# Image-text transformer with quantised feed-forward and top-one mixture of experts

A Trainium2 kernel in raw Bass, and a series of changes to it. Each change is traced through the code, then its result is given.

The kernel runs five instruction streams, one per engine, on hand-placed SBUF regions and eight PSUM banks, the streams ordered against each other only by semaphores. Image patches and text tokens become feature columns in hT; attention, a feed-forward block over eight groups of four images, and a second attention follow, most stages alternating two buffers by parity. A router then gives each of 2176 tokens a row in a table sorted by expert, padded to tiles of 128 rows. gp scatters the rows into xs, the 24 tiles pass through pe, act and dve with weights picked by `tei`, and sp stores each result tile into ys. At the end gp gathers rows of ys back through posu, dve adds them to tm and sp writes the output.

## The inputs

The reference program's inputs, by name, type and shape:

~~~text
x: float32 [32, 96, 96, 3]
x_txt: int32 [32, 32]
L0_tok_W_proj: float32 [256, 768]
L0_tok_b_proj: float32 [256]
L0_tok_pos_emb: float32 [36, 256]
L0_txt_weights: float32 [1026, 256]
L0_attn_ln_gamma: float32 [256]
L0_attn_ln_beta: float32 [256]
L0_attn_Wq: float32 [32, 32]
L0_attn_bq: float32 [32]
L0_attn_Wk: float32 [32, 32]
L0_attn_bk: float32 [32]
L0_attn_Wv: float32 [32, 32]
L0_attn_bv: float32 [32]
L0_attn_Wp: float32 [32, 32]
L0_attn_u_bias: float32 [8, 32]
L0_attn_v_bias: float32 [8, 32]
L0_attn_Wo: float32 [256, 256]
L0_attn_bo: float32 [256]
L0_ffn_w1: float32 [1024, 256]
L0_ffn_conv_w: float32 [1024, 1, 3]
L0_ffn_conv_b: float32 [1024]
L0_ffn_w2: float32 [256, 1024]
L1_attn_qkv_w: float32 [48, 256]
L1_attn_qkv_b: float32 [48]
L1_attn_proj_w: float32 [256, 256]
L1_attn_proj_b: float32 [256]
L1_ffn_Wr: float32 [8, 256]
L1_ffn_br: float32 [8]
L1_ffn_W1: float32 [8, 1024, 256]
L1_ffn_b1: float32 [8, 1024]
L1_ffn_W2: float32 [8, 256, 1024]
L1_ffn_b2: float32 [8, 256]
~~~

## The kernel

This version passes the check below. Parts that the changes do not touch are left out, as marked.

~~~python
import numpy as np
import concourse.bass as bass
from concourse import mybir
from contextlib import ExitStack
F32 = mybir.dt.float32
BF16 = mybir.dt.bfloat16
I32 = mybir.dt.int32
U32 = mybir.dt.uint32
ALU = mybir.AluOpType
ACT = mybir.ActivationFunctionType
AX = mybir.AxisListType
RED = bass.bass_isa.ReduceOp
P = 128
B, S_IMG, S_TXT = 32, 36, 32
S = S_IMG + S_TXT
NTOK = B * S
D = 256
C = D // P
TILES = NTOK // P
PAIRS = TILES // 2
LN_STEPS = PAIRS + 1
HALF = 6
PARTS = ((0, 2 * HALF), (2 * HALF, TILES))
PATCH = 768
KP = PATCH // P
EG = 4
EGN = B // EG * S_IMG
NTXT = B * S_TXT
TAB = S_TXT + 2
H, DH = 8, 32
HC = H // C
DEEP = 4
LAG = 5
SP1 = S + 1
FF = 1024
FJ = FF // P
GB = 4
GN = GB * S
GROUPS = B // GB
HS = 16
NREP = 16
E = 8
MAX_TILES = (NTOK + E * (P - 1)) // P
DOWN_AFTER = 4
EPS = 1e-5
MAGIC = 1.5 * 2.0 ** 23
PSUM_W = 512
WE = C * FF + FJ * D
W_EARLY = 4
DIAG_SLOT, RAW_SLOT = 4, 5
INVERT_AT = 5
ROUND_AT = 2
LARGEST_AT = 0
OUT_AT = 7
DOWN_AT = 4
PE_CHUNKS = (0, 2, 3, 4, 6)
PE_BANKS = (2, 3, 2, 3, 2)
UP_BANKS = (0, 1, 6, 7)
AHEAD = 3
TAPS_LAG = 2
SILU_LAG = 2
def wait(e, sem, v):
    if isinstance(v, int) and v <= 0:
        return
    e.wait_ge(sem, v)
def program(nc, a, out):
    ctx = ExitStack()
    with ctx:
        def sb(name, shape, dt=F32):
            return ctx.enter_context(nc.sbuf_tensor(name, shape, dt))
        def sem(name):
            return ctx.enter_context(nc.semaphore(name))
        moe_w = sb("moe_w", [P, E * WE])
        hT_t = sb("hT", [P, C * NTOK])
        yT_t = sb("yT", [P, C * NTOK])
        tm_t = sb("tm", [P, TILES * D])
        hT = hT_t[:, :].rearrange("p (c n) -> p c n", c=C)
        yT = yT_t[:, :].rearrange("p (c n) -> p c n", c=C)
        tm = tm_t[:, :].rearrange("p (t d) -> p t d", t=TILES)
        class Region:
            def __init__(self, tensor, at, end):
                self.tensor, self.at, self.end = tensor, at, end
            def take(self, shape, dt=F32, parts=P):
                n = int(np.prod(shape))
                words = n // 2 if dt == BF16 else n
                v = self.tensor[0:parts, self.at:self.at + words]
                self.at += words
                assert self.at <= self.end, (self.at, self.end)
                if dt != F32:
                    v = v.bitcast(dt)
                if len(shape) == 2:
                    v = v.rearrange("p (a b) -> p a b", a=shape[0])
                if len(shape) == 3:
                    v = v.rearrange("p (a b c) -> p a b c", a=shape[0], b=shape[1])
                return v
        def last_experts():
            return Region(moe_w, (E - 2) * WE, E * WE)
# ... lines 98 to 129 left out
        padv = r.take([NTXT], parts=TAB)
        r = Region(yT_t, 0, C * NTOK)
        tok_i = r.take([NTXT], I32, TAB)
        tokf = r.take([NTXT], parts=TAB)
        gidx = r.take([NTXT], parts=TAB)
# ... lines 135 to 177 left out
        uu = [r.take([GB, S + 2]) for _ in range(len(UP_BANKS))]
        tt = {j: r.take([GB, S]) for j in range(FJ) if j not in PE_CHUNKS}
        am = [r.take([GN]) for _ in range(2)]
        r = Region(moe_w, DIAG_SLOT * WE, (DIAG_SLOT + 1) * WE)
# ... lines 182 to 184 left out
        fo = [r.take([C, GN]) for _ in range(2)]
        ziT = yT_t[:, 0:NTOK].bitcast(BF16).rearrange("p (c n) -> p c n", c=C)
        rsb = yT_t[:, NTOK:2 * NTOK]
        wqkv = sb("wqkv", [P, C * 3 * HS])
        wqkv_v = wqkv[:, :].rearrange("p (c n) -> p c n", c=C)
# ... lines 190 to 207 left out
        z3 = hT_t[:, :].rearrange("p (t d) -> p t d", t=TILES)
        r = Region(yT_t, 0, C * NTOK)
        zTs = [r.take([C, 2 * P]) for _ in range(2)]
        oh = r.take([TILES, E])
        ohb = r.take([TILES, E], BF16)
        rt = r.take([TILES, E])
        rcol = r.take([TILES])
        rev = r.take([E])
        thr = r.take([E, TILES])
        cmp_ = r.take([E, TILES])
        cntp = r.take([E])
        cntb = r.take([E], BF16)
        nt = r.take([E])
        tend = r.take([E])
        tst = r.take([E])
        it24 = r.take([MAX_TILES, E])
        te = r.take([MAX_TILES])
        triu = r.take([P], BF16)
        onesb = r.take([P], BF16)
        posu = sb("posu", [P, TILES], U32)
        tei = sb("tei", [1, MAX_TILES], I32)
        used = sb("used", [1, 2], I32)
        zeros = Region(moe_w, RAW_SLOT * WE, (RAW_SLOT + 1) * WE).take([MAX_TILES // 3 * D])
        b2 = wi
        b1 = sb("b1", [P, E * FJ])
        r = Region(yT_t, 0, C * NTOK)
        xt = [r.take([D]) for _ in range(2)]
        xT = [r.take([D]) for _ in range(2)]
        h1 = r.take([FF])
        hTm = r.take([FJ, P])
        ysb = [r.take([D]) for _ in range(2)]
        b1s = [r.take([FJ]) for _ in range(2)]
        GATH = 6
        fg = z3
        ps = ctx.enter_context(nc.psum_tensor("ps", [P, 8, PSUM_W], F32))
        scr = [nc.dram_tensor(f"shift{i}", [H, S * SP1], F32, kind="Internal").ap() for i in range(2)]
        xs = nc.dram_tensor("sorted_rows", [MAX_TILES * P, D], F32, kind="Internal").ap()
        ys = nc.dram_tensor("sorted_out", [MAX_TILES * P, D], F32, kind="Internal").ap()
        (pool_past, sync_past, ld_emb, ld_txt, ld_ln, ld_at, ld_w12, ld_ff, ld_a1, ld_pj, ld_rt, ld_b2, ld_pe, ld_moe, ld_moe5, ld_moe467,
         consts, iotas, txt_step, posb_ok, emb_mm, emb_out, txt_mm, txt_out,
         ln_staged, ln_tokps, ln_tok, ln_bn, ln_ba, ln_mv, ln_ve, ln_rstd, ln_z, ln_zT, ln_out,
         q_z, q_amax, q_step, q_inv, q_mul, q_diag, q_bps,
         wq_abs, wq_sum, wq_mean, wq_inv, wq_a, wq_b, wq_done, pj_done) = [sem(n) for n in (
# ... lines 251 to 264 left out
        (a1_y, a1_qps, a1_kps, a1_q, a1_k, a1_vps, a1_v, a1_wps, a1_w, a1_ops, a1_o, a1_pps, a1_res) = [
            sem(n) for n in (
                "a1_y a1_qps a1_kps a1_q a1_k a1_vps a1_v a1_wps a1_w a1_ops a1_o a1_pps a1_res").split()]
        (z_kept, rt_c, rt_lgps, rt_lg, rt_step, rt_cntps, rt_pos, rt_te, rt_pps, rt_cb, sc_zero, sc_rows,
         mo_b1, mo_xTps, mo_xT, mo_h1ps, mo_h1a, mo_h1b, mo_hTps, mo_hTa, mo_hTb, mo_yps, mo_y,
         fin_add, fin_out, st_zero) = [
            sem(n) for n in (
                "z_kept rt_c rt_lgps rt_lg rt_step rt_cntps rt_pos rt_te rt_pps rt_cb sc_zero sc_rows "
                "mo_b1 mo_xTps mo_xT mo_h1ps mo_h1a mo_h1b mo_hTps mo_hTa mo_hTb mo_yps mo_y "
                "fin_add fin_out st_zero").split()]
        ld_patch = [sem(f"ld_patch{i}") for i in range(EG)]
        at_out = [sem(f"at_out{i}") for i in range(2)]
        at_in = [sem(f"at_in{i}") for i in range(2)]
        mo_xin = [sem(f"mo_xin{i}") for i in range(2)]
        mo_yout = [sem(f"mo_yout{i}") for i in range(2)]
        fin_in = [sem(f"fin_in{i}") for i in range(GATH)]
        block = ctx.enter_context(nc.Block())
        def tokps(par):
            return ps[:, par, :]
        def zTps(par):
            return ps[:, 2 + par, :]
        def pairs_then_last(e, step, last):
            step(0, 0, 2)
            step(1, 1, 2)
            with e.Fori(1, PAIRS // 2) as i:
                step(2 * i, 0, 2)
                step(2 * i + 1, 1, 2)
            last(PAIRS, 0, 1)
        def on_pe(g, j):
            return g * len(PE_CHUNKS) + sum(c <= j for c in PE_CHUNKS)
        def on_dve(g, j):
            return g * (FJ - len(PE_CHUNKS)) + sum(c <= j for c in range(FJ) if c not in PE_CHUNKS)
        def batches(e, part, order):
            def step(i, q):
                for name, lag in order:
                    b, turn = DEEP * i + q - lag, (DEEP // 2) * i + (q - lag) // 2
                    if not isinstance(b, int) or 0 <= b < B:
                        part[name](b, (q - lag) % DEEP, turn)
            for s in range(2 * DEEP):
                step(s // DEEP, s % DEEP)
            with e.Fori(2, B // DEEP) as i:
                for q in range(DEEP):
                    step(i, q)
# ... lines 308 to 310 left out
        def _(sp):
# ... lines 312 to 326 left out
            for t, n in ((wqkv, "wqkv"), (bq1, "bq1"), (bk1, "bk1"), (bv1, "bv1"), (pjb, "pjb")):
                sp.dma_start(t[:, :], a[n]).then_inc(ld_a1, 16)
            for t, n in ((wr, "wr"), (br, "br"), (b1, "b1")):
                sp.dma_start(t[:, :], a[n]).then_inc(ld_rt, 16)
            for e in range(W_EARLY):
                sp.dma_start(moe_w[:, e * WE:(e + 1) * WE], a["moe_w"][:, e]).then_inc(ld_moe, 16)
            def scores_back(b, q, turn):
                par = q % 2
                wait(sp, at_s, b - 1)
                sp.sem_inc(sync_past, 1)
                sp.wait_ge(at_out[par], 16 * turn + 16)
                sp.dma_start(poss[par].rearrange("p a (h c) -> p (a h) c", c=S),
                             scr[par][:, S:S + S * S].rearrange("h (i c) -> i h c", c=S)).then_inc(at_in[par], 16)
            def scores_out(b, q, turn):
                par = q % 2
                wait(sp, at_in[par], 16 * turn)
                sp.sem_inc(sync_past, 1)
                sp.wait_ge(at_posp, b + 1)
                sp.dma_start(scr[par].rearrange("h (i c) -> i h c", c=SP1),
                             posp[par].rearrange("p a (h c) -> p (a h) c", c=SP1)).then_inc(at_out[par], 16)
            batches(sp, {"back": scores_back, "out": scores_out}, [("back", 2), ("out", 1)])
            sp.wait_ge(st_zero, 1)
            for n in range(3):
                k = MAX_TILES // 3 * P
                for rows in (xs, ys):
                    sp.dma_start(rows[n * k:(n + 1) * k, :].rearrange("(p t) d -> p (t d)", p=P),
                                 zeros).then_inc(sc_zero, 16)
            sp.wait_ge(sc_zero, 96)
            sp.dma_start(pj_raw, a["pj"]).then_inc(ld_pj, 16)
            sp.wait_ge(pj_done, 1)
            sp.dma_start(moe_w[:, RAW_SLOT * WE:(RAW_SLOT + 1) * WE], a["moe_w"][:, RAW_SLOT]).then_inc(ld_moe5, 16)
            sp.wait_ge(ff_res, GROUPS)
            for e in (DIAG_SLOT, *range(RAW_SLOT + 1, E)):
                sp.dma_start(moe_w[:, e * WE:(e + 1) * WE], a["moe_w"][:, e]).then_inc(ld_moe467, 16)
            sp.dma_start(b2[:, :], a["b2"]).then_inc(ld_b2, 16)
            def rows_in(i, par):
                wait(sp, mo_xTps, i - 1)
                sp.dma_start(xt[par], xs[bass.ds(i * P, P), :]).then_inc(mo_xin[par], 16)
            def rows_out(i, par):
                sp.wait_ge(mo_y, i + 1)
                sp.dma_start(ys[bass.ds(i * P, P), :], ysb[par]).then_inc(mo_yout[par], 16)
            sp.wait_ge(sc_rows, 16 * TILES)
            rows_in(0, 0)
            rows_in(1, 1)
            with sp.Fori(0, MAX_TILES // 2 - 1) as i:
                for par in range(2):
                    rows_in(2 * i + 2 + par, par)
                    rows_out(2 * i + par, par)
            rows_out(MAX_TILES - 2, 0)
            rows_out(MAX_TILES - 1, 1)
            for t in range(TILES):
                sp.wait_ge(fin_add, t + 1)
                sp.dma_start(out[t * P:(t + 1) * P, :], tm[:, t]).then_inc(fin_out, 16)
            sp.wait_ge(fin_out, 16 * TILES)
        @block.gpsimd
        def _(gp):
# ... lines 383 to 403 left out
            gp.tensor_copy(identb[:, :], ident[:, :]).then_inc(consts, 1)
            def past(gp):
                gp.sem_inc(pool_past, 1)
            def ln_rstd_all(k):
                for part, (lo, hi) in enumerate(PARTS):
# ... lines 409 to 413 left out
                    else:
                        gp.tensor_scalar(ve[:, lo:hi], var[:, lo:hi], EPS, None, ALU.add).then_inc(ln_ve, 1)
                    gp.wait_ge(ln_ve, n)
                    gp.tensor_tensor(rstd[:, lo:hi], ve[:, lo:hi], neg_half[:, lo:hi], ALU.pow).then_inc(ln_rstd, 1)
# ... lines 418 to 420 left out
            def y_slice(b, q, turn):
                wait(gp, at_vps, b - 3)
                gp.tensor_copy(yst[q], yT[:, :, bass.ds(b * S, S)]).then_inc(at_y, 1)
            def weight_sums(b, q, turn):
                if isinstance(b, int) and b == 2:
                    for n in range(2):
                        gp.wait_ge(wq_abs, n + 1)
                        gp.partition_all_reduce(wsum[:, 2 + n:3 + n], w1m[:, n:n + 1], P,
                                                RED.add).then_inc(wq_sum, 1)
            def subtract_max(b, q, turn):
                gp.wait_ge(at_mx, b + 1)
                gp.tensor_tensor(sx[q % 2], sx[q % 2], mx[q % 2].unsqueeze(2).to_broadcast([S, H, S]),
                                 ALU.subtract).then_inc(at_sub, 1)
# ... lines 434 to 436 left out
            gp.wait_ge(wq_done, 2)
            gp.memset(zeros, 0.0).then_inc(st_zero, 1)
            gp.wait_ge(ld_ff, 32)
            gp.wait_ge(at_pbd, 2)
            for n, j in enumerate(PE_CHUNKS):
                for k in range(3):
                    ins = gp.tensor_scalar(diag[:, n, k], ident[:, :], convw[:, 3 * j + k:3 * j + k + 1], None,
                                           ALU.mult)
            ins.then_inc(ff_diag, 1)
            ln_rstd_all(1)
            def step_diagonal(u, par, n):
                wait(gp, q_bps, u - 1)
                past(gp)
                for m in range(n):
                    ins = gp.tensor_tensor(stage[par][:, m * P:(m + 1) * P], ident[:, :],
# ... lines 452 to 459 left out
            def quantise(g, par):
                gp.wait_ge(ff_am, g + 1)
                wait(gp, ff_fo, g - 1)
                past(gp)
                gp.partition_all_reduce(mr[par], am[par], P, RED.absmax).then_inc(ff_red, 1)
                gp.wait_ge(ff_red, g + 1)
                past(gp)
                gp.tensor_scalar(mr[par], mr[par], EPS, 1.0 / 127.0, ALU.max, ALU.mult).then_inc(ff_mr, 1)
                if isinstance(g, int) and g == GROUPS - 1:
                    return
                gp.wait_ge(ff_mi, g + 1)
                gp.tensor_tensor(sv[par], sv[par], mi[par].unsqueeze(1).to_broadcast([P, FJ, GN]),
                                 ALU.mult).then_inc(ff_mul, 1)
            def ff_add(g, par):
                gp.wait_ge(ff_fo, g + 1)
                gp.tensor_tensor(hT[:, :, bass.ds(g * GN, GN)], hT[:, :, bass.ds(g * GN, GN)], fo[par],
                                 ALU.add).then_inc(ff_res, 1)
                gp.wait_ge(ff_res, g + 1)
                gp.sem_inc(ff_fo_free, 1)
            gp.sem_inc(ff_fo_free, 2)
            quantise(0, 0)
            def two_groups(i):
                quantise(2 * i + 1, 1)
                ff_add(2 * i, 0)
                quantise(2 * i + 2, 0)
                ff_add(2 * i + 1, 1)
            two_groups(0)
            with gp.Fori(1, GROUPS // 2 - 1) as i:
                two_groups(i)
            quantise(GROUPS - 1, 1)
            ff_add(GROUPS - 2, 0)
            ff_add(GROUPS - 1, 1)
            ln_rstd_all(2)
            ln_rstd_all(3)
            gp.wait_ge(rt_lg, LN_STEPS)
            gp.iota(rev, [[-1, E]], base=E, channel_multiplier=0,
                    allow_small_or_imprecise_dtypes=True).then_inc(rt_c, 1)
            gp.iota(thr, [[0, E], [P, TILES]], base=0, channel_multiplier=0,
                    allow_small_or_imprecise_dtypes=True).then_inc(rt_c, 1)
            gp.iota(it24, [[1, MAX_TILES], [0, E]], base=0, channel_multiplier=0,
                    allow_small_or_imprecise_dtypes=True).then_inc(rt_c, 1)
            gp.memset(onesb, 1.0).then_inc(rt_c, 1)
            gp.wait_ge(rt_c, 4)
            gp.affine_select(out=triu, in_=onesb, compare_op=ALU.is_gt, fill=0.0, base=0,
                             pattern=[[1, P]], channel_multiplier=-1).then_inc(rt_c, 1)
            gp.wait_ge(rt_pos, 1)
            gp.wait_ge(z_kept, LN_STEPS)
            gp.wait_ge(sc_zero, 96)
            for t in range(TILES):
                gp.indirect_dma_start(xs, bass.IndirectOffsetOnAxis(ap=posu[:, t:t + 1], axis=0),
                                      z3[:, t], None).then_inc(sc_rows, 16)
            gp.wait_ge(rt_te, 1)
            gp.wait_ge(sc_rows, 16 * TILES)
            counts = [gp.value_load(used[0:1, par:par + 1], min_val=8 * (NTOK // P), max_val=8 * MAX_TILES)
                      for par in range(2)]
            for par in range(2):
                gp.wait_ge(mo_yout[par], counts[par])
            past(gp)
            for t in range(TILES):
                wait(gp, fin_in[t % GATH], 16 * (t // GATH))
                gp.indirect_dma_start(fg[:, t], None, ys,
                                      bass.IndirectOffsetOnAxis(ap=posu[:, t:t + 1], axis=0)
                                      ).then_inc(fin_in[t % GATH], 16)
        @block.scalar
        def _(act):
            act.dma_start(tok_i, a["x_txt"]).then_inc(ld_txt, 16)
            act.dma_start(tab, a["table"]).then_inc(ld_emb, 16)
            act.dma_start(wp_bd, a["wp"]).then_inc(ld_pe, 16)
            act.dma_start(pe_bd, a["pe_bd"]).then_inc(ld_pe, 16)
            for m in range(4):
                c, half = m // 2, m % 2
                act.wait_ge(txt_mm, m + 1)
                dst = hT[:, c].rearrange("p (b s) -> p b s", s=S)[:, half * B // 2:(half + 1) * B // 2, S_IMG:S]
                act.activation(dst, ps[:, 4 + m, 0:PSUM_W].rearrange("p (b s) -> p b s", s=S_TXT),
                               ACT.Copy).then_inc(txt_out, 1)
            for c in range(C):
                act.wait_ge(at_pbps, c + 1)
                act.activation(pbd[:, c], ps[:, 4 + c, 0:HC * SP1], ACT.Copy).then_inc(at_pbd, 1)
            def evac_tok(k):
                def step(u, par, n):
                    g = k * LN_STEPS + u
                    act.wait_ge(ln_tokps, g + 1)
                    act.activation(tm_t[:, bass.ds(u * 2 * D, n * D)], tokps(par)[:, 0:n * D],
                                   ACT.Copy).then_inc(ln_tok, 1)
                pairs_then_last(act, step, step)
# ... lines 545 to 575 left out
            def exps(b, q, turn):
                act.wait_ge(at_sub, b + 1)
                wait(act, at_pTps, b - 1)
                act.activation(pr[q % 2], sx[q % 2], ACT.Exp, scale=1.0 / D ** 0.5).then_inc(at_p, 1)
            def evac_v(b, q, turn):
                act.wait_ge(at_vps, b + 1)
                wait(act, at_ctxps, b - 1)
                act.activation(vaug[q % 2][:, :, 0:DH], ps[0:S, 1, 0:D].rearrange("p (h d) -> p h d", h=H),
                               ACT.Copy).then_inc(at_v, 1)
            def evac_ctxT(b, q, turn):
                act.wait_ge(at_ctxTps, b + 1)
                wait(act, at_wops, b)
                act.activation(ctxT, ps[:, 0, 0:C * S].rearrange("p (c n) -> p c n", c=C), ACT.Identity,
                               bias=bv0[:, 0:1]).then_inc(at_ctxT, 1)
            def evac_pT(b, q, turn):
                act.wait_ge(at_pTps, b + 1)
                wait(act, at_ctxps, b)
                act.activation(prT.rearrange("p (a h) c -> p a (h c)", a=C), ps[0:S, 6:8, 0:HC * S],
                               ACT.Copy).then_inc(at_pT, 1)
            def evac_pos(b, q, turn):
                act.wait_ge(at_posps, b + 1)
                wait(act, at_out[q % 2], 16 * turn)
                act.activation(posp[q % 2], ps[0:S, 2:4, 0:HC * SP1], ACT.Copy).then_inc(at_posp, 1)
# ... lines 599 to 603 left out
            def tap_mid(g, j):
                act.wait_ge(ff_u, g * FJ + j + 1)
                wait(act, ff_s, (g - 1) * FJ + j + 1)
                act.activation(tt[j], uu[j % 4][:, :, 1:S + 1], ACT.Identity, bias=convb[:, j:j + 1],
                               scale=convw[:, 3 * j + 1:3 * j + 2]).then_inc(ff_t1, 1)
# ... lines 609 to 620 left out
            def ff_group(g, gpar):
                for j in range(FJ + SILU_LAG):
                    if j < FJ and j not in PE_CHUNKS:
                        tap_mid(g, j)
                    if j >= SILU_LAG:
                        silu(g, gpar, j - SILU_LAG)
            act.wait_ge(ld_ff, 32)
            ff_group(0, 0)
            ff_group(1, 1)
            with act.Fori(1, GROUPS // 2) as i:
                ff_group(2 * i, 0)
                ff_group(2 * i + 1, 1)
            evac_tok(2)
            evac_zT(2)
            def evac_q7(g, par):
                act.wait_ge(a1_qps, g + 1)
                wait(act, a1_wps, g - 1)
                act.activation(q7[par], ps[0:HS, 0, 0:GN], ACT.Identity, bias=bq1[:, 0:1]).then_inc(a1_q, 1)
            def evac_k7(g, par):
                act.wait_ge(a1_kps, g + 1)
                act.activation(k7[par], ps[0:HS, 1, 0:GN], ACT.Identity, bias=bk1[:, 0:1]).then_inc(a1_k, 1)
            def evac_o7(g, par):
                act.wait_ge(a1_ops, g + 1)
                act.activation(o7[par], ps[0:HS, 4, 0:GN], ACT.Copy).then_inc(a1_o, 1)
# ... lines 645 to 649 left out
            evac_k7(1, 1)
            with act.Fori(1, GROUPS // 2) as i:
                for par in range(2):
                    evac_q7(2 * i + par, par)
# ... lines 654 to 658 left out
            def evac_x(i, par):
                act.wait_ge(mo_xTps, i + 1)
                wait(act, mo_h1ps, i - 1)
                act.activation(xT[par], ps[:, 6 + par, 0:D], ACT.Copy).then_inc(mo_xT, 1)
            def evac_h(i, par):
                act.wait_ge(mo_h1ps, i + 1)
                wait(act, mo_hTps, i)
                act.activation(h1[:, 0:PSUM_W], ps[:, 0, :], ACT.Copy).then_inc(mo_h1a, 1)
            def relu_a(i, par):
                act.wait_ge(mo_hTps, i + 1)
                act.wait_ge(mo_b1, i + 1)
                for j in range(FJ // 2):
                    ins = act.activation(hTm[:, j], ps[:, 2, j * P:(j + 1) * P], ACT.Relu,
                                         bias=b1s[par][:, j:j + 1])
                ins.then_inc(mo_hTa, 1)
            def expert_step(i, par, more=True):
                evac_h(i, par)
                if more:
                    evac_x(i + 1, 1 - par)
                relu_a(i, par)
            evac_x(0, 0)
            expert_step(0, 0)
            expert_step(1, 1)
            with act.Fori(1, MAX_TILES // 2 - 1) as i:
                expert_step(2 * i, 0)
                expert_step(2 * i + 1, 1)
            expert_step(MAX_TILES - 2, 0)
            expert_step(MAX_TILES - 1, 1, more=False)
        @block.vector
        def _(dve):
            n = [0]
            def step(ins):
                n[0] += 1
                ins.then_inc(txt_step, 1)
            def after_step():
                dve.wait_ge(txt_step, n[0])
# ... lines 695 to 698 left out
            step(dve.scalar_tensor_tensor(sepv, tokf, 4.0, gidx, ALU.is_equal, ALU.mult))
            step(dve.tensor_scalar(padv, gidx, 1.0, None, ALU.add))
            after_step()
            step(dve.tensor_tensor(sepv, sepv, base, ALU.max))
# ... lines 703 to 727 left out
            def ternary_part(b, q, turn):
# ... lines 729 to 743 left out
                elif b == 3:
                    dve.wait_ge(wq_inv, 1)
                    for n, raw in enumerate((w1raw, w2raw)):
                        dve.tensor_scalar(raw, raw, wsum[:, n:n + 1], MAGIC, ALU.mult, ALU.add).then_inc(wq_a, 1)
                elif b in (4, 5):
                    dve.wait_ge(wq_a, n + 1)
                    dve.tensor_scalar(raw, raw, -MAGIC, -1.0, ALU.add, ALU.max).then_inc(wq_b, 1)
                elif b in (6, 7):
                    dve.wait_ge(wq_b, n + 1)
                    dve.tensor_scalar(wi_n, raw, 1.0, None, ALU.min).then_inc(wq_done, 1)
            def stage_in(k, u, par, n):
                g = k * LN_STEPS + u
                wait(dve, ln_tokps, g - 1)
                dve.tensor_copy(stage[par][:, 0:n * D].rearrange("p (c n) -> p c n", c=C),
                                hT[:, :, bass.ds(u * 2 * P, n * P)]).then_inc(ln_staged, 1)
# ... lines 759 to 765 left out
            def moments(k, part):
# ... lines 767 to 774 left out
                dve.scalar_tensor_tensor(m[:, 3], m[:, 1], 0.25, m[:, 1], ALU.mult, ALU.mult)
                dve.tensor_scalar(mean[:, lo:hi], m[:, 2], 0.5, None, ALU.mult).then_inc(ln_ba, 1)
                dve.wait_ge(ln_ba, n + 2)
                dve.scalar_tensor_tensor(var[:, lo:hi], m[:, 0], 1.0 / D, m[:, 3], ALU.mult,
# ... lines 779 to 821 left out
            dve.tensor_scalar(bqu[:, :], bqu[:, :], wsum[:, 0:1], None, ALU.add)
            dve.tensor_scalar(bqv[:, :], bqv[:, :], wsum[:, 0:1], None, ALU.add).then_inc(at_bias, 1)
            dve.wait_ge(at_bias, 1)
            def norm_ctx(b, q, turn):
# ... lines 826 to 869 left out
            def z_tiles(i, n):
                for m in range(n):
                    t = 4 * i + m
                    x = tm_t[:, bass.ds(t * D, D)]
                    dve.tensor_scalar(x, x, mean[:, bass.ds(t, 1)], rstd[:, bass.ds(t, 1)],
                                      ALU.subtract, ALU.mult).then_inc(q_z, 1)
# ... lines 876 to 887 left out
            def quant_step(u, par, n):
                g = LN_STEPS + u
                for m in range(n):
                    t = 2 * u + m
                    x = tm_t[:, bass.ds(t * D, D)]
                    ins = dve.tensor_scalar(x, x, qinv[:, bass.ds(t, 1)], MAGIC, ALU.mult, ALU.add)
                ins.then_inc(q_mul, 1)
                wait(dve, ln_zT, g - 1)
                dve.wait_ge(q_mul, u + 1)
                dve.tensor_scalar(zb[par][:, 0:n * D], tm_t[:, bass.ds(u * 2 * D, n * D)], -MAGIC, None,
                                  ALU.add).then_inc(ln_z, 1)
            dve.wait_ge(ln_tokps, 2 * LN_STEPS)
# ... lines 900 to 918 left out
            def largest(g, gpar):
                dve.wait_ge(ff_s, (g + 1) * FJ)
                dve.tensor_reduce(am[gpar], sv[gpar].rearrange("p j n -> p n j"), AX.X, ALU.max,
                                  apply_absolute_value=True).then_inc(ff_am, 1)
            def invert(g, gpar):
                dve.wait_ge(ff_mr, g + 1)
                dve.reciprocal(mi[gpar], mr[gpar]).then_inc(ff_mi, 1)
            def round_si(g, gpar):
                dve.wait_ge(ff_mul, g + 1)
                wait(dve, ff_ops, g)
                dve.tensor_scalar(si, sv[gpar], MAGIC, -MAGIC, ALU.add, ALU.add).then_inc(ff_si, 1)
            def ff_out(g, gpar):
                dve.wait_ge(ff_ops, g + 1)
# ... lines 932 to 936 left out
            def ff_group(g, gpar):
                for j in range(FJ + TAPS_LAG):
                    if j < FJ:
                        dequant(g, j)
                    if TAPS_LAG <= j and j - TAPS_LAG not in PE_CHUNKS:
                        taps(g, j - TAPS_LAG)
                    if j == ROUND_AT and (not isinstance(g, int) or g > 1):
                        round_si(g - 2, gpar)
                    if j == LARGEST_AT and (not isinstance(g, int) or g > 0):
                        largest(g - 1, 1 - gpar)
                    if j == OUT_AT and (not isinstance(g, int) or g > 1):
                        ff_out(g - 2, gpar)
                    if j == INVERT_AT and (not isinstance(g, int) or g > 0):
                        invert(g - 1, 1 - gpar)
            dve.wait_ge(ln_out, 2 * LN_STEPS)
            dve.wait_ge(ff_pad, len(UP_BANKS))
            for g in range(4):
                ff_group(g, g % 2)
            with dve.Fori(2, GROUPS // 2) as i:
                ff_group(2 * i, 0)
                ff_group(2 * i + 1, 1)
            def pair_in(*us):
                for u in us:
                    stage_in(2, u, u % 2, 2 if u < PAIRS else 1)
            def pair_stats(*us):
                for u in us:
                    stats(2, u, u % 2, 2 if u < PAIRS else 1)
# ... lines 964 to 994 left out
            def y_group(g, par):
                dve.tensor_copy(y7[par], yT[:, :, bass.ds(g * GN, GN)]).then_inc(a1_y, 1)
            def evac_v7(g, par):
                dve.wait_ge(a1_vps, g + 1)
                wait(dve, a1_ops, g - 1)
                dve.tensor_tensor(v7[par], ps[0:S, 2, 0:GB * HS].rearrange("p (b d) -> p b d", b=GB),
                                  bv1[:, :].unsqueeze(1).to_broadcast([S, GB, HS]), ALU.add).then_inc(a1_v, 1)
            def mask7(g, par):
                dve.wait_ge(a1_wps, g + 1)
                dve.tensor_tensor(w7[par], ps[0:S, 3, 0:GN].rearrange("p (b n) -> p b n", b=GB),
                                  cmask[:, :].unsqueeze(1).to_broadcast([S, GB, S]), ALU.mult).then_inc(a1_w, 1)
# ... lines 1006 to 1012 left out
            def step7(s, par, more=True):
                mask7(s - 1, 1 - par)
                evac_v7(s, par)
                if more:
                    y_group(s + 1, 1 - par)
                add7(s - 1, 1 - par)
# ... lines 1019 to 1023 left out
            step7(1, 1)
            with dve.Fori(1, GROUPS // 2 - 1) as i:
                for par in range(2):
                    step7(2 * i + par, par)
# ... lines 1028 to 1039 left out
            n[0] = 0
            def rstep(ins):
                n[0] += 1
                ins.then_inc(rt_step, 1)
                dve.wait_ge(rt_step, n[0])
            dve.wait_ge(rt_c, 5)
            dve.wait_ge(rt_lg, LN_STEPS)
            rstep(dve.tensor_reduce(rcol, lgv, AX.X, ALU.max))
            rstep(dve.tensor_tensor(rt, lgv, rcol.unsqueeze(2).to_broadcast([P, TILES, E]), ALU.is_equal))
            rstep(dve.tensor_tensor(rt, rt, rev.unsqueeze(1).to_broadcast([P, TILES, E]), ALU.mult))
            rstep(dve.tensor_reduce(rcol, rt, AX.X, ALU.max))
            rstep(dve.tensor_tensor(oh, rev.unsqueeze(1).to_broadcast([P, TILES, E]),
                                    rcol.unsqueeze(2).to_broadcast([P, TILES, E]), ALU.is_equal))
            dve.tensor_copy(ohb, oh)
            rstep(dve.tensor_reduce(cntp, oh.rearrange("p t e -> p e t"), AX.X, ALU.add))
            dve.tensor_copy(cntb, cntp).then_inc(rt_cb, 1)
            dve.wait_ge(rt_cntps, 1)
            rstep(dve.tensor_copy(nt, ps[:, 5, 0:E]))
            rstep(dve.tensor_tensor(cmp_, nt.unsqueeze(2).to_broadcast([P, E, TILES]), thr, ALU.is_gt))
            rstep(dve.tensor_reduce(nt, cmp_, AX.X, ALU.add))
            rstep(dve.tensor_tensor_scan(tend, onesf[:, 0:E], nt, 0.0, ALU.mult, ALU.add))
            rstep(dve.tensor_tensor(tst, tend, nt, ALU.subtract))
            rstep(dve.tensor_scalar(tst, tst, float(P), None, ALU.mult))
            dve.wait_ge(rt_pps, 1)
            rstep(dve.tensor_tensor(rt, ps[:, 6, 0:TILES * E].rearrange("p (t e) -> p t e", e=E),
                                    tst.unsqueeze(1).to_broadcast([P, TILES, E]), ALU.add))
            rstep(dve.tensor_tensor(rt, rt, oh, ALU.mult))
            rstep(dve.tensor_reduce(rcol, rt, AX.X, ALU.add))
            dve.tensor_copy(posu[:, :], rcol).then_inc(rt_pos, 1)
            rstep(dve.tensor_tensor(it24, it24, tend.unsqueeze(1).to_broadcast([P, MAX_TILES, E]), ALU.is_ge))
            rstep(dve.tensor_reduce(te, it24, AX.X, ALU.add))
            for par in range(2):
                rstep(dve.tensor_scalar(cntp[0:1, par:par + 1], tend[0:1, E - 1:E], 0.5, (0.25, -0.25)[par],
                                        ALU.mult, ALU.add))
            rstep(dve.tensor_scalar(cntp[0:1, 0:2], cntp[0:1, 0:2], MAGIC, -MAGIC, ALU.add, ALU.add))
            dve.tensor_scalar(used[:, :], cntp[0:1, 0:2], 16.0, None, ALU.mult)
            dve.tensor_scalar(tei[:, :], te[0:1, :], float(E - 1), None, ALU.min).then_inc(rt_te, 1)
            def evac_h(i, par):
                dve.wait_ge(mo_h1ps, i + 1)
                wait(dve, mo_hTps, i)
                dve.tensor_copy(h1[:, PSUM_W:FF], ps[:, 1, :]).then_inc(mo_h1b, 1)
            def relu_b(i, par):
                dve.wait_ge(mo_hTps, i + 1)
                dve.wait_ge(mo_b1, i + 1)
                for j in range(FJ // 2, FJ):
                    ins = dve.tensor_scalar(hTm[:, j], ps[:, 3, (j - FJ // 2) * P:(j - FJ // 2 + 1) * P],
                                            b1s[par][:, j:j + 1], 0.0, ALU.add, ALU.max)
                ins.then_inc(mo_hTb, 1)
            def out_y(i, ii, par):
                e = dve.value_load(tei[0:1, bass.ds(i, 1)], min_val=0, max_val=E - 1)
                dve.wait_ge(mo_yps, i + 1)
                wait(dve, mo_yout[par], 16 * ii)
                dve.tensor_tensor(ysb[par], ps[:, 4 + par, 0:D], b2[:, bass.ds(e * D, D)],
                                  ALU.add).then_inc(mo_y, 1)
            def bias_slice(i, par):
                e = dve.value_load(tei[0:1, bass.ds(i, 1)], min_val=0, max_val=E - 1)
                dve.tensor_copy(b1s[par], b1[:, bass.ds(e * FJ, FJ)]).then_inc(mo_b1, 1)
            dve.wait_ge(rt_te, 1)
            bias_slice(0, 0)
            bias_slice(1, 1)
            dve.wait_ge(ld_b2, 16)
            evac_h(0, 0)
            relu_b(0, 0)
            evac_h(1, 1)
            out_y(0, 0, 0)
            relu_b(1, 1)
            bias_slice(2, 0)
            def two_tiles(i):
                for par in range(2):
                    s = 2 * i + par
                    evac_h(s, par)
                    out_y(s - 1, i + par - 1, 1 - par)
                    relu_b(s, par)
                    if not isinstance(s, int) or s + 1 < MAX_TILES:
                        bias_slice(s + 1, 1 - par)
            two_tiles(1)
            with dve.Fori(2, MAX_TILES // 2 - 1) as i:
                two_tiles(i)
            two_tiles(MAX_TILES // 2 - 1)
            out_y(MAX_TILES - 1, MAX_TILES // 2 - 1, 1)
            for t in range(TILES):
                dve.wait_ge(fin_in[t % GATH], 16 * (t // GATH + 1))
                dve.tensor_tensor(tm[:, t], tm[:, t], fg[:, t], ALU.add).then_inc(fin_add, 1)
        @block.tensor
        def _(pe):
            pe.wait_ge(ld_emb, 64)
            for g in range(EG):
                pe.wait_ge(ld_patch[g], 16)
                for c in range(C):
                    m = g * C + c
                    wait(pe, emb_out, m - 3)
                    for k in range(KP):
                        ins = pe.matmul(ps[:, m % 4, 0:EGN], wproj[:, k, c * P:(c + 1) * P],
                                        patches[:, g, k], start=(k == 0), stop=(k == KP - 1))
                    ins.then_inc(emb_mm, 1)
            pe.wait_ge(txt_step, 11)
            for m in range(4):
                c, half = m // 2, m % 2
                pe.matmul(ps[:, 4 + m, 0:PSUM_W], tab[:, c * P:(c + 1) * P],
                          sepv[:, half * PSUM_W:(half + 1) * PSUM_W], start=True, stop=True).then_inc(txt_mm, 1)
# ... lines 1140 to 1195 left out
            def content(b, q, turn):
                pe.wait_ge(at_qkv, b + 1)
                wait(pe, at_s, b)
                for c in range(C):
                    ins = pe.matmul(ps[0:S, 4 + c, 0:HC * S], qu[q][:, c], kbd[q][:, c], start=True, stop=True)
                ins.then_inc(at_cps, 1)
            def project_v(b, q, turn):
                wait(pe, at_ctx, b)
                for c in range(C):
                    ins = pe.matmul(ps[0:S, 1, c * P:(c + 1) * P], yst[q][:, c], wv_bd[:, :],
                                    start=True, stop=True)
                ins.then_inc(at_vps, 1)
            def transpose_ctx(b, q, turn):
                pe.wait_ge(at_ctx, b + 1)
                pe.wait_ge(at_qkv, b + 5 if not isinstance(b, int) else min(b + 5, B))
                flat = ctxn.rearrange("p h d -> p (h d)")
                for c in range(C):
# ... lines 1213 to 1229 left out
            def position(b, q, turn):
                pe.wait_ge(at_qkv, b + 1)
                wait(pe, at_posp, b)
                for c in range(C):
                    ins = pe.matmul(ps[0:S, 2 + c, 0:HC * SP1], qv[:, c], pbd[:, c], start=True, stop=True)
                ins.then_inc(at_posps, 1)
# ... lines 1236 to 1278 left out
            def ff_group(g):
                for j in range(AHEAD):
                    up(g, j)
                for j in range(FJ):
                    if j + AHEAD < FJ:
                        up(g, j + AHEAD)
                    if j in PE_CHUNKS:
                        convolve(g, j)
                    if j == DOWN_AT and (not isinstance(g, int) or g > 1):
                        down(g - 2)
            pe.wait_ge(ln_out, 2 * LN_STEPS)
            pe.wait_ge(wq_done, 2)
            pe.wait_ge(ff_diag, 1)
            for g in range(3):
                ff_group(g)
            with pe.Fori(3, GROUPS) as g:
                ff_group(g)
            down(GROUPS - 2)
# ... lines 1297 to 1414 left out
            def hidden_T(i, par):
                pe.wait_ge(mo_h1a, i + 1)
                pe.wait_ge(mo_h1b, i + 1)
                wait(pe, mo_hTa, i)
                wait(pe, mo_hTb, i)
                for j in range(FJ):
                    ins = pe.transpose(ps[:, 2 + j // 4, j % 4 * P:(j % 4 + 1) * P], h1[:, j * P:(j + 1) * P],
                                       ident[:, :])
                ins.then_inc(mo_hTps, 1)
            def down_e(i, par):
                e = pe.value_load(tei[0:1, bass.ds(i, 1)], min_val=0, max_val=E - 1)
                pe.wait_ge(mo_hTa, i + 1)
                pe.wait_ge(mo_hTb, i + 1)
                wait(pe, mo_y, i - 1)
                for j in range(FJ):
# ... lines 1430 to 1444 left out
            hidden_T(1, 1)
            def two_tiles(i):
                for par in range(2):
                    s = 2 * i + par
                    up_e(s, par)
                    down_e(s - 1, 1 - par)
                    rows_T(s + 1, i + par, 1 - par)
                    hidden_T(s, par)
# ... lines 1453 to 1464 left out
def lay_out(i):
    def cols(v):
        return v.reshape(-1, P).T
    def feat(w):
        return w.T.reshape(-1, P, w.shape[0]).transpose(1, 0, 2)
    def heads(w):
        m = np.zeros((P, P), w.dtype)
        for h in range(HC):
            m[h * DH:(h + 1) * DH, h * DH:(h + 1) * DH] = w
        return m
    def every(v):
        return np.broadcast_to(v.reshape(1, -1), (P, v.size))
# ... lines 1477 to 1492 left out
    return {
# ... lines 1494 to 1503 left out
        "bq": np.tile(i["L0_attn_bq"], HC).reshape(P, 1),
        "bk": np.tile(i["L0_attn_bk"], HC).reshape(P, 1),
        "bv": np.tile(i["L0_attn_bv"], HC).reshape(P, 1),
# ... lines 1507 to 1525 left out
def kernel(**inputs):
# ... lines 1527 to 1531 left out
    for name, v in lay_out({k: _np.asarray(v) for k, v in inputs.items()}).items():
        v = _np.ascontiguousarray(v)
        arrays[f"in_{name}"] = v
        args[name] = nc.dram_tensor(f"in_{name}", v.shape, mybir.dt.from_np(v.dtype), kind="ExternalInput").ap()
    out = nc.dram_tensor("out_rows", (NTOK, D), F32, kind="ExternalOutput").ap()
# ... lines 1537 to 1540 left out
~~~

## The check

Each version is built for the chip and then run in the instruction-level simulator with its race detector on. The run must end, and the outputs must be finite and agree with the reference within bounds. A version can fail by a data race (a PSUM bank conflict among them), a semaphore race, a deadlock, NaN or inf, wrong values, a read of memory that it has not written, or a refusal by the build. The simulator fills memory that was never written with NaN and refuses most reads of bytes that still belong to an earlier tile.

## Change 1, to the kernel above

~~~diff
--- before.py
+++ after.py
@@ -348,10 +348,9 @@
             sp.wait_ge(st_zero, 1)
             for n in range(3):
                 k = MAX_TILES // 3 * P
-                for rows in (xs, ys):
-                    sp.dma_start(rows[n * k:(n + 1) * k, :].rearrange("(p t) d -> p (t d)", p=P),
-                                 zeros).then_inc(sc_zero, 16)
-            sp.wait_ge(sc_zero, 96)
+                sp.dma_start(xs[n * k:(n + 1) * k, :].rearrange("(p t) d -> p (t d)", p=P),
+                             zeros).then_inc(sc_zero, 16)
+            sp.wait_ge(sc_zero, 48)
             sp.dma_start(pj_raw, a["pj"]).then_inc(ld_pj, 16)
             sp.wait_ge(pj_done, 1)
             sp.dma_start(moe_w[:, RAW_SLOT * WE:(RAW_SLOT + 1) * WE], a["moe_w"][:, RAW_SLOT]).then_inc(ld_moe5, 16)
@@ -504,7 +503,7 @@
                              pattern=[[1, P]], channel_multiplier=-1).then_inc(rt_c, 1)
             gp.wait_ge(rt_pos, 1)
             gp.wait_ge(z_kept, LN_STEPS)
-            gp.wait_ge(sc_zero, 96)
+            gp.wait_ge(sc_zero, 48)
             for t in range(TILES):
                 gp.indirect_dma_start(xs, bass.IndirectOffsetOnAxis(ap=posu[:, t:t + 1], axis=0),
                                       z3[:, t], None).then_inc(sc_rows, 16)
~~~

The change stops zero-filling ys, so that sp fills only xs from zeros, and lowers both waits on sc_zero from 96 to 48. Two things are to be checked: whether every row of ys that the final gathers read through posu has been written by rows_out when the waits on mo_yout pass, and whether sc_zero at 48 means that all fills of xs have landed.

`rows_out` stores whole tiles of 128 rows for i = 0 to 21 in its loop, then for 22 and 23. `used` is `tend[0:1, E - 1:E]` times 0.5, plus or minus 0.25, rounded and multiplied by 16: 19 tiles give 160 and 144, the ten even and nine odd tiles. `out_y` waits on `mo_yout[par]` for `16 * ii` before it rewrites `ysb[par]`, so one store per parity is in flight and 16k means that the first k have landed. `posu` adds a rank within the expert to `tst`, which is 128 times the tiles before it; `nt` is the count divided by 128, rounded up. Every gathered row thus lies below 128 times `tend[E-1]`, in a tile already stored.

The loop over n issues three fills of 1024 rows each, 3072 in all, the size of xs. Each adds 16, so 48 is the whole total and no subset reaches it. sp waits for the same 48 before it reloads the slot that holds `zeros`, so nothing overwrites the source early.

Verdict: it passes the check.

Result: the version passed the check.

## Change 2, on top of change 1

~~~diff
--- before.py
+++ after.py
@@ -48,7 +48,7 @@
 WE = C * FF + FJ * D
 W_EARLY = 4
 DIAG_SLOT, RAW_SLOT = 4, 5
-INVERT_AT = 5
+INVERT_AT = 4
 ROUND_AT = 2
 LARGEST_AT = 0
 OUT_AT = 7
@@ -226,7 +226,6 @@
         onesb = r.take([P], BF16)
         posu = sb("posu", [P, TILES], U32)
         tei = sb("tei", [1, MAX_TILES], I32)
-        used = sb("used", [1, 2], I32)
         zeros = Region(moe_w, RAW_SLOT * WE, (RAW_SLOT + 1) * WE).take([MAX_TILES // 3 * D])
         b2 = wi
         b1 = sb("b1", [P, E * FJ])
@@ -507,15 +506,23 @@
             for t in range(TILES):
                 gp.indirect_dma_start(xs, bass.IndirectOffsetOnAxis(ap=posu[:, t:t + 1], axis=0),
                                       z3[:, t], None).then_inc(sc_rows, 16)
+            def bias_slice(i, par):
+                e = gp.value_load(tei[0:1, bass.ds(i, 1)], min_val=0, max_val=E - 1)
+                wait(gp, mo_hTa, i - 1)
+                wait(gp, mo_hTb, i - 1)
+                past(gp)
+                gp.tensor_copy(b1s[par], b1[:, bass.ds(e * FJ, FJ)]).then_inc(mo_b1, 1)
             gp.wait_ge(rt_te, 1)
+            bias_slice(0, 0)
+            bias_slice(1, 1)
+            with gp.Fori(1, MAX_TILES // 2) as i:
+                bias_slice(2 * i, 0)
+                bias_slice(2 * i + 1, 1)
             gp.wait_ge(sc_rows, 16 * TILES)
-            counts = [gp.value_load(used[0:1, par:par + 1], min_val=8 * (NTOK // P), max_val=8 * MAX_TILES)
-                      for par in range(2)]
-            for par in range(2):
-                gp.wait_ge(mo_yout[par], counts[par])
-            past(gp)
+            gp.wait_ge(mo_yout[0], 16 * MAX_TILES // 2)
+            gp.wait_ge(mo_yout[1], 16 * MAX_TILES // 2)
             for t in range(TILES):
-                wait(gp, fin_in[t % GATH], 16 * (t // GATH))
+                wait(gp, fin_add, t - GATH + 1)
                 gp.indirect_dma_start(fg[:, t], None, ys,
                                       bass.IndirectOffsetOnAxis(ap=posu[:, t:t + 1], axis=0)
                                       ).then_inc(fin_in[t % GATH], 16)
@@ -1067,11 +1074,6 @@
             dve.tensor_copy(posu[:, :], rcol).then_inc(rt_pos, 1)
             rstep(dve.tensor_tensor(it24, it24, tend.unsqueeze(1).to_broadcast([P, MAX_TILES, E]), ALU.is_ge))
             rstep(dve.tensor_reduce(te, it24, AX.X, ALU.add))
-            for par in range(2):
-                rstep(dve.tensor_scalar(cntp[0:1, par:par + 1], tend[0:1, E - 1:E], 0.5, (0.25, -0.25)[par],
-                                        ALU.mult, ALU.add))
-            rstep(dve.tensor_scalar(cntp[0:1, 0:2], cntp[0:1, 0:2], MAGIC, -MAGIC, ALU.add, ALU.add))
-            dve.tensor_scalar(used[:, :], cntp[0:1, 0:2], 16.0, None, ALU.mult)
             dve.tensor_scalar(tei[:, :], te[0:1, :], float(E - 1), None, ALU.min).then_inc(rt_te, 1)
             def evac_h(i, par):
                 dve.wait_ge(mo_h1ps, i + 1)
@@ -1090,31 +1092,22 @@
                 wait(dve, mo_yout[par], 16 * ii)
                 dve.tensor_tensor(ysb[par], ps[:, 4 + par, 0:D], b2[:, bass.ds(e * D, D)],
                                   ALU.add).then_inc(mo_y, 1)
-            def bias_slice(i, par):
-                e = dve.value_load(tei[0:1, bass.ds(i, 1)], min_val=0, max_val=E - 1)
-                dve.tensor_copy(b1s[par], b1[:, bass.ds(e * FJ, FJ)]).then_inc(mo_b1, 1)
             dve.wait_ge(rt_te, 1)
-            bias_slice(0, 0)
-            bias_slice(1, 1)
             dve.wait_ge(ld_b2, 16)
             evac_h(0, 0)
             relu_b(0, 0)
             evac_h(1, 1)
             out_y(0, 0, 0)
             relu_b(1, 1)
-            bias_slice(2, 0)
             def two_tiles(i):
                 for par in range(2):
                     s = 2 * i + par
                     evac_h(s, par)
                     out_y(s - 1, i + par - 1, 1 - par)
                     relu_b(s, par)
-                    if not isinstance(s, int) or s + 1 < MAX_TILES:
-                        bias_slice(s + 1, 1 - par)
             two_tiles(1)
-            with dve.Fori(2, MAX_TILES // 2 - 1) as i:
+            with dve.Fori(2, MAX_TILES // 2) as i:
                 two_tiles(i)
-            two_tiles(MAX_TILES // 2 - 1)
             out_y(MAX_TILES - 1, MAX_TILES // 2 - 1, 1)
             for t in range(TILES):
                 dve.wait_ge(fin_in[t % GATH], 16 * (t // GATH + 1))
~~~

The change moves bias_slice from dve to gp, drops used for full-count waits on mo_yout, paces the final gathers by fin_add, folds the last two_tiles into its loop and sets INVERT_AT to 4. Two things are to be checked: whether gp rewrites each b1s buffer only after relu_a and relu_b have read it, and whether invert's wait on ff_mr can always be met.

gp is now the only writer of `b1s`, with 2 + 2 × 11 = 24 copies, one per tile. The copy for tile i replaces the slice of tile i - 2. Before it, gp waits for `mo_hTa` and `mo_hTb` at i - 1; each rises by one per tile, on the last instruction of `relu_a` or `relu_b`, so both have finished tiles 0 to i - 2. In the other direction, both wait for `mo_b1` at i + 1, which only copy i supplies. No read sees an early or late slice.

In dve's group g, `largest(g - 1, ...)` stands at j = 0 and `invert(g - 1, ...)` now at j = 4. `quantise(g - 1)` waits for `ff_am` at g, given by that `largest`, and for `ff_fo` at g - 2, which concerns group g - 3, whose `ff_out` call stands in group g - 1. The previous `quantise` needs `ff_mi` at g - 1, from `invert(g - 2, ...)` in group g - 1. The move only passes `invert` ahead of `dequant(g, 5)`, since chunk 3 has no taps on dve. Nothing in that chain needs it, so `ff_mr` arrives.

Verdict: it passes the check.

Result: the version passed the check.

## Change 3, on top of change 2

~~~diff
--- before.py
+++ after.py
@@ -226,6 +226,7 @@
         onesb = r.take([P], BF16)
         posu = sb("posu", [P, TILES], U32)
         tei = sb("tei", [1, MAX_TILES], I32)
+        used = sb("used", [1, 2], I32)
         zeros = Region(moe_w, RAW_SLOT * WE, (RAW_SLOT + 1) * WE).take([MAX_TILES // 3 * D])
         b2 = wi
         b1 = sb("b1", [P, E * FJ])
@@ -519,8 +520,11 @@
                 bias_slice(2 * i, 0)
                 bias_slice(2 * i + 1, 1)
             gp.wait_ge(sc_rows, 16 * TILES)
-            gp.wait_ge(mo_yout[0], 16 * MAX_TILES // 2)
-            gp.wait_ge(mo_yout[1], 16 * MAX_TILES // 2)
+            counts = [gp.value_load(used[0:1, par:par + 1], min_val=8 * (NTOK // P), max_val=8 * MAX_TILES)
+                      for par in range(2)]
+            for par in range(2):
+                gp.wait_ge(mo_yout[par], counts[par])
+            past(gp)
             for t in range(TILES):
                 wait(gp, fin_add, t - GATH + 1)
                 gp.indirect_dma_start(fg[:, t], None, ys,
@@ -1074,6 +1078,11 @@
             dve.tensor_copy(posu[:, :], rcol).then_inc(rt_pos, 1)
             rstep(dve.tensor_tensor(it24, it24, tend.unsqueeze(1).to_broadcast([P, MAX_TILES, E]), ALU.is_ge))
             rstep(dve.tensor_reduce(te, it24, AX.X, ALU.add))
+            for par in range(2):
+                rstep(dve.tensor_scalar(cntp[0:1, par:par + 1], tend[0:1, E - 1:E], 0.5, (0.25, -0.25)[par],
+                                        ALU.mult, ALU.add))
+            rstep(dve.tensor_scalar(cntp[0:1, 0:2], cntp[0:1, 0:2], MAGIC, -MAGIC, ALU.add, ALU.add))
+            dve.tensor_scalar(used[:, :], cntp[0:1, 0:2], 16.0, None, ALU.mult)
             dve.tensor_scalar(tei[:, :], te[0:1, :], float(E - 1), None, ALU.min).then_inc(rt_te, 1)
             def evac_h(i, par):
                 dve.wait_ge(mo_h1ps, i + 1)
~~~

The change brings back used, computed on dve, and makes gp wait on mo_yout for those counts instead of the full number of tiles. Two things are to be checked: whether the gathers read only bytes of ys that rows_out has written once mo_yout reaches counts, and whether used is complete and holds the right count per parity when gp loads it after rt_te.

`posu` is a rank within the expert plus `tst`, 128 times the tiles in front of that expert, so every gathered row lies below 128 times `tend[E-1]`. `rows_out` stores tile i whole and adds 16 to `mo_yout[i % 2]`. `out_y` waits for `16 * ii` on that semaphore before it writes `ysb[par]` again, so a second store of the same parity cannot start filling the count of the first. At 16k, the first k tiles of that parity are in ys. Stores still running go to tiles above those gathered.

The count is half of `tend[E-1]` plus 0.25 or minus 0.25, rounded by `MAGIC`, times 16. An even 20 gives 10 and 10; an odd 19 gives 9.75 and 9.25, so 10 and 9, the numbers of even and odd tiles. Each step is an `rstep` that waits for itself, except the last write of `used`. gp passed `rt_te` and then `bias_slice(2 * i + 1, 1)` for tile 23, which needs `mo_hTb` at 22. dve raises that many instructions after `used`, so the loads read finished values.

Verdict: it passes the check.

Result: the version passed the check.

## Change 4, to the kernel above

~~~diff
--- before.py
+++ after.py
@@ -48,7 +48,7 @@
 WE = C * FF + FJ * D
 W_EARLY = 4
 DIAG_SLOT, RAW_SLOT = 4, 5
-INVERT_AT = 5
+INVERT_AT = 4
 ROUND_AT = 2
 LARGEST_AT = 0
 OUT_AT = 7
@@ -508,7 +508,18 @@
             for t in range(TILES):
                 gp.indirect_dma_start(xs, bass.IndirectOffsetOnAxis(ap=posu[:, t:t + 1], axis=0),
                                       z3[:, t], None).then_inc(sc_rows, 16)
+            def bias_slice(i, par):
+                e = gp.value_load(tei[0:1, bass.ds(i, 1)], min_val=0, max_val=E - 1)
+                wait(gp, mo_hTa, i - 1)
+                wait(gp, mo_hTb, i - 1)
+                past(gp)
+                gp.tensor_copy(b1s[par], b1[:, bass.ds(e * FJ, FJ)]).then_inc(mo_b1, 1)
             gp.wait_ge(rt_te, 1)
+            bias_slice(0, 0)
+            bias_slice(1, 1)
+            with gp.Fori(1, MAX_TILES // 2) as i:
+                bias_slice(2 * i, 0)
+                bias_slice(2 * i + 1, 1)
             gp.wait_ge(sc_rows, 16 * TILES)
             counts = [gp.value_load(used[0:1, par:par + 1], min_val=8 * (NTOK // P), max_val=8 * MAX_TILES)
                       for par in range(2)]
@@ -516,7 +527,7 @@
                 gp.wait_ge(mo_yout[par], counts[par])
             past(gp)
             for t in range(TILES):
-                wait(gp, fin_in[t % GATH], 16 * (t // GATH))
+                wait(gp, fin_add, t - GATH + 1)
                 gp.indirect_dma_start(fg[:, t], None, ys,
                                       bass.IndirectOffsetOnAxis(ap=posu[:, t:t + 1], axis=0)
                                       ).then_inc(fin_in[t % GATH], 16)
@@ -1091,31 +1102,22 @@
                 wait(dve, mo_yout[par], 16 * ii)
                 dve.tensor_tensor(ysb[par], ps[:, 4 + par, 0:D], b2[:, bass.ds(e * D, D)],
                                   ALU.add).then_inc(mo_y, 1)
-            def bias_slice(i, par):
-                e = dve.value_load(tei[0:1, bass.ds(i, 1)], min_val=0, max_val=E - 1)
-                dve.tensor_copy(b1s[par], b1[:, bass.ds(e * FJ, FJ)]).then_inc(mo_b1, 1)
             dve.wait_ge(rt_te, 1)
-            bias_slice(0, 0)
-            bias_slice(1, 1)
             dve.wait_ge(ld_b2, 16)
             evac_h(0, 0)
             relu_b(0, 0)
             evac_h(1, 1)
             out_y(0, 0, 0)
             relu_b(1, 1)
-            bias_slice(2, 0)
             def two_tiles(i):
                 for par in range(2):
                     s = 2 * i + par
                     evac_h(s, par)
                     out_y(s - 1, i + par - 1, 1 - par)
                     relu_b(s, par)
-                    if not isinstance(s, int) or s + 1 < MAX_TILES:
-                        bias_slice(s + 1, 1 - par)
             two_tiles(1)
-            with dve.Fori(2, MAX_TILES // 2 - 1) as i:
+            with dve.Fori(2, MAX_TILES // 2) as i:
                 two_tiles(i)
-            two_tiles(MAX_TILES // 2 - 1)
             out_y(MAX_TILES - 1, MAX_TILES // 2 - 1, 1)
             for t in range(TILES):
                 dve.wait_ge(fin_in[t % GATH], 16 * (t // GATH + 1))
~~~

The change moves bias_slice from dve to gp, paces the final gathers by fin_add, folds the last two_tiles into its loop and sets INVERT_AT to 4, keeping used and the zero fill of ys. Two things are to be checked: whether gp's waits on mo_hTa and mo_hTb protect each b1s buffer from early overwriting, and whether the gathers and dve's additions can always advance through fin_add and fin_in.

The copy for tile i goes to `b1s[i % 2]` and replaces the slice of tile i - 2. gp first waits for `mo_hTa` and `mo_hTb` at i - 1. `relu_a` and `relu_b` raise these once per tile, on the last of their four instructions, so i - 1 means that tiles 0 to i - 2 have been read on both engines. Tiles 0 and 1 replace no slice and need no wait. dve has lost every call of its own, so gp alone makes the 24 increments of `mo_b1`, and i + 1 means that slice i is in place.

Gathers 0 to 5 have a bound of at most 0 and start at once, on six different semaphores. Gather 6 needs `fin_add` at 1, which is the addition of tile 0, and the wait in front of that addition is for `fin_in[0]` at 16, from gather 0. In general gather t needs addition t - 6, which needs gather t - 6. The last, gather 16, needs `fin_add` at 11; its addition needs `fin_in[4]` at 48, supplied by gathers 4, 10 and 16. Every wait points to an earlier tile or the tile's own gather, so no circle closes.

Verdict: it passes the check.

Result: the version passed the check.

## Change 5, on top of change 4

~~~diff
--- before.py
+++ after.py
@@ -1102,7 +1102,12 @@
                 wait(dve, mo_yout[par], 16 * ii)
                 dve.tensor_tensor(ysb[par], ps[:, 4 + par, 0:D], b2[:, bass.ds(e * D, D)],
                                   ALU.add).then_inc(mo_y, 1)
+            def bias_slice(i, par):
+                e = dve.value_load(tei[0:1, bass.ds(i, 1)], min_val=0, max_val=E - 1)
+                dve.tensor_copy(b1s[par], b1[:, bass.ds(e * FJ, FJ)]).then_inc(mo_b1, 1)
             dve.wait_ge(rt_te, 1)
+            bias_slice(0, 0)
+            bias_slice(1, 1)
             dve.wait_ge(ld_b2, 16)
             evac_h(0, 0)
             relu_b(0, 0)
~~~

The change defines bias_slice on dve again and calls it there for tiles 0 and 1, in addition to gp's calls for every tile. Two things are to be checked: whether the writes of b1s by dve and gp are ordered by a semaphore, and whether the count in mo_b1 that relu_a and relu_b wait for still stands for the slice of their own tile.

dve passes `dve.wait_ge(rt_te, 1)` and its first `bias_slice(0, 0)` writes `b1s[0]`. gp passes `gp.wait_ge(rt_te, 1)` and its own `bias_slice(0, 0)` writes the same eight columns. `rt_te` is raised by the `tensor_scalar` that writes `tei`, one step ahead of dve's copy, so it tells gp nothing about that copy. The other lines give no order either: `wait(gp, mo_hTa, i - 1)` and its twin have v = -1 and return, and `past(gp)` increments `pool_past` without waiting. dve in turn waits for nothing from gp there. The two writes are unordered.

`mo_b1` now receives 24 increments from gp and 2 from dve. `relu_a(2)` waits for 3, which dve's two copies and gp's copy of tile 0 already supply, so it may read tile 0's slice in `b1s[0]`. This second fault needs tile 2; the write pair occurs at tile 0 and is met first.

The pair itself stores equal values, so wrong numbers would come from the shifted count and not from the overlap. The check sees a data race on `b1s[0]`.

Verdict: it fails with a data race.

Result: the version failed with a data race.

~~~text
RaceCondition: Single-core race (core 0)
WRITE(yT) without proper synchronization with prior op WRITE(yT) which is DVE instruction #823, but this WRITE is only synchronized with DVE instructions through #822.
Prior Instruction I-3710 : DVE TensorCopy out=[dt.float32@yT_set+3584:[[4352, 128], [1, 8]]] in=[dt.float32@b1_set:R[DVE_tmp_3715][[64, 128], [1, 8]]]  update:S[mo_b1]++1
Current Instruction I-725 :  PL TensorCopy out=[dt.float32@yT_set+3584:[[4352, 128], [1, 8]]] in=[dt.float32@b1_set:R[Pool_tmp_730][[64, 128], [1, 8]]]  update:S[mo_b1]++1
~~~

## Change 6, on top of change 4

~~~diff
--- before.py
+++ after.py
@@ -527,7 +527,7 @@
                 gp.wait_ge(mo_yout[par], counts[par])
             past(gp)
             for t in range(TILES):
-                wait(gp, fin_add, t - GATH + 1)
+                wait(gp, fin_in[t % GATH], 16 * (t // GATH))
                 gp.indirect_dma_start(fg[:, t], None, ys,
                                       bass.IndirectOffsetOnAxis(ap=posu[:, t:t + 1], axis=0)
                                       ).then_inc(fin_in[t % GATH], 16)
~~~

The change makes each final gather on gp wait for the earlier gather on the same fin_in semaphore instead of for dve's progress in fin_add. Two things are to be checked: whether each gather writes a part of fg that no pending read or write still uses, and whether fin_in at dve's threshold means that the gather of that very tile has landed.

`fg` is `z3`, with 17 parts, and gather t writes only `fg[:, t]`. No part is written by two gathers. The earlier readers of these parts on gp are the scatters into xs, and gp has passed `gp.wait_ge(sc_rows, 16 * TILES)`, which is 17 × 16 = 272, the full total. The later reader is dve's addition of tile t, which comes after the gather. dve's progress on tile t - 6 concerns another part, so a gather may run ahead of it without touching anything in use.

The six semaphores are shared by tiles with equal t modulo 6. Gather 6 waits for `fin_in[0]` at 16 and gather 12 for 32, so each starts only when the previous one on its semaphore has landed, and their increments cannot mix. dve waits for `16 * (t // GATH + 1)`: 16 for tile 0, 32 for tile 6, 48 for tile 12. Each threshold needs all 16 increments of that tile's own gather. Inside the loop the gathers wait on one another alone, backwards in t, so they advance, and dve follows them.

Verdict: it passes the check.

Result: the version passed the check.
